# A change to a kernel

A Trainium2 kernel in raw Bass. Each change is traced through the code before it is run; then its result is given, and at the end why.

## The inputs

The reference program's inputs, by name, type and shape:

~~~text
x: float32 [16, 112, 256]
ctx_1024: float32 [16, 375, 256]
fside_BxSxS2_0: float32 [16, 112, 375]
mask_BxSxS2_ik1: int32 [16, 112, 375]
g_xattn: float32 [1]
g_ffn: float32 [1]
L0_xattn_wq_k: float32 [256, 256]
L0_xattn_wq_b: float32 [256]
L0_xattn_wk_k: float32 [256, 256]
L0_xattn_wk_b: float32 [256]
L0_xattn_wv_k: float32 [256, 256]
L0_xattn_wv_b: float32 [256]
L0_xattn_wo_k: float32 [256, 256]
L0_xattn_wo_b: float32 [256]
L0_ffn_norm_weight: float32 [256]
L0_ffn_router_w: float32 [8, 256]
L0_ffn_sw1: float32 [256, 1024]
L0_ffn_sb1: float32 [1024]
L0_ffn_sw2: float32 [1024, 256]
L0_ffn_sb2: float32 [256]
L0_ffn_ew1: float32 [8, 256, 1024]
L0_ffn_eb1: float32 [8, 1024]
L0_ffn_ew2: float32 [8, 1024, 256]
L0_ffn_eb2: float32 [8, 256]
~~~

## The kernel

This version passes the check below. Parts that the changes do not touch are left out, as marked.

~~~python
from contextlib import ExitStack
import concourse.bass as bass
from concourse import mybir
F32, F16, I32 = mybir.dt.float32, mybir.dt.float16, mybir.dt.int32
ALU = mybir.AluOpType
ACT = mybir.ActivationFunctionType
AX = mybir.AxisListType
P = 128
B, S, D = 16, 112, 256
S2, H = 375, 16
DH = D // H
T = B * S
NT = T // P
NTP = 8
KC = 3
KP = S2 // KC
ND = D // P
E, F = 8, 1024
NF = F // P
W2_CUTS = 4
TILE = 256
ST = T // TILE
RT = (2 * T + E * (TILE - 1)) // TILE
ZEROS = B - 4
# ... lines 25 to 33 stand in the diff
BIAS_TILES = 2
LEAD = 3
QB = 4
QC = B // QB
Q_TILES = [range(-(-c * QB * S // P), -(-(c + 1) * QB * S // P)) for c in range(QC)]
FIRST, OTHERS = slice(0, Q_TILES[0].stop), slice(Q_TILES[0].stop, NT)
W_ORDER = (1, 0, 2, 3)
HI, LO = 0, 1
PASSES = ((HI, HI), (HI, LO), (LO, HI))
QUAD = 4
ORDER = [h + d for h in range(0, H, 2 * QUAD) for d in (0, 2, 4, 6, 1, 3, 5, 7)]
SLOT = 64
STACK = 3 * DH
PAIR = SLOT + STACK
# ... lines 48 to 54 stand in the diff
                   sw1, sb1, sw2, sb2, ew1, eb1, ew2, eb2, out):
    x_rows = x.rearrange("b s d -> (b s) d")
# ... lines 57 to 64 stand in the diff
        def sem(name):
            return st.enter_context(nc.semaphore(name))
        x_sb = sb("x_sb", [P, NT, D], F32)
        xnT = sb("xnT", [P, 2, ND, T], F16)
        oT = xnT
        x2T = xnT
# ... lines 71 to 77 stand in the diff
        qb = qb_words.bitcast(F16).rearrange("p (a j e t) -> p a j e t", a=2, j=H // 2, e=2)
# ... lines 79 to 85 stand in the diff
        kT = sb("kT", [P, 2, ND, S2], F16)
        ctx_in = sb("ctx_in", [KP, 2, KC, D], F32)
        ctx_pair = sb("ctx_pair", [KP, 2, KC, D], F16)
        ctxT = sb("ctxT", [P, 2, ND, S2P], F16)
        mask_in = sb("mask_in", [S, 2, S2], I32)
        neg = sb("neg", [S, 2, S2], F32)
        gp_in = sb("gp_in", [S, 2, S2], F32)
        gpT = sb("gpT", [KP, 2, KC, S], F32)
        probs_all = sb("probs", [P, PROBS * S2], F32)
        probs = probs_all[0:S].rearrange("p (n k) -> p n k", n=PROBS)
        XT = 2 * ND * TILE
        xT = probs_all[:, :].bitcast(F16)[:, 0:2 * XT]
# ... lines 98 to 103 left out
        wpair = sb("wpair", [P, 4, 2, ND, D], F16)
# ... lines 105 to 108 left out
        bv_high = sb("bv_high", [BV_ROWS[1] + 1, D], F16)
        bv_rows = sb("bv_rows", [P, D], F16)
        bv_ones = sb("bv_ones", [P, P], F16)
# ... lines 112 to 117 left out
        routerT = sb("routerT", [P, 2, ND, E], F16)
        gates = sb("gates", [P, 2], F32)
        ident = sb("ident", [P, P], F32)
        ident16 = sb("ident16", [P, P], F16)
        tri = sb("tri", [P, P], F16)
        ones16 = sb("ones16", [P, P], F16)
        stats = sb("stats", [P, NT, 6], F32)
        mv = sb("mv", [P, NT, 2], F32)
        nrm = sb("nrm", [P, 8, NT], F32)
        rt = sb("rt", [P, 6, NT, E], F32)
        order = sb("order", [P, E], F32)
        before = sb("before", [P, 2, NTP + NT, E], F32)
        top = sb("top", [P, 10, NT], F32)
        count16 = sb("count16", [P, 3, NT, E], F16)
        est = sb("est", [P, 6, E + E], F32)
# ... lines 133 to 141 stand in the diff
        wstage = w2s[:, :, :].rearrange("p (n c) d -> p n c d", n=4)
        b1_in = w1s[0:E + 1, 0]
        w1 = sb("w1", [P, 2, 2, ND, F], F16)
        w2 = sb("w2", [P, 2, 2, NF, D], F16)
        PAD = 2 * DH
        values_pad = [w[0:KP, 1].rearrange("p a n c -> p (a n c)").bitcast(F32)[:, 0:KC * (H + 1) * PAD].rearrange(
            "p (c n) -> p c n", c=KC) for w in (w1, w2)]
# ... lines 149 to 155 stand in the diff
        in_small, in_bias = sem("in_small"), sem("in_bias")
        in_ctx = [sem(f"in_ctx{p}") for p in range(2)]
        in_mask = [sem(f"in_mask{p}") for p in range(2)]
        in_gp = [sem(f"in_gp{p}") for p in range(2)]
        consts = sem("consts")
        dve_step, act_step = sem("dve_step"), sem("act_step")
        dve_ask, act_ask, act_gave = sem("dve_ask"), sem("act_ask"), sem("act_gave")
        w_hi, w_lo = sem("w_hi"), sem("w_lo")
        small_T, small_out = sem("small_T"), sem("small_out")
# ... lines 165 to 182 left out
        z_done = sem("z_done")
        gap_zero, pad_zero, sent_zero, sum_zero = sem("gap_zero"), sem("pad_zero"), sem("sent_zero"), sem("sum_zero")
        cnt_made, rank_mm, slot_made, tiles_made, scattered = (
            sem("cnt_made"), sem("rank_mm"), sem("slot_made"), sem("tiles_made"), sem("scattered"))
        in_w1, in_w2 = sem("in_w1"), sem("in_w2")
        in_b2 = sem("in_b2")
        sb2_added = sem("sb2_added")
        w1_hi, w1_lo, w2_hi, w2_lo = sem("w1_hi"), sem("w1_lo"), sem("w2_hi"), sem("w2_lo")
        xT_in, words_sent = sem("xT_in"), sem("words_sent")
# ... lines 192 to 199 stand in the diff
            return ps[0:rows, n, 0:cols]
        POOL_HEADS = (2, 6, 8, 12)
        NPOOL, NDVE = len(POOL_HEADS), H - len(POOL_HEADS)
        def by_pool(n):
            return sum(m <= n for m in POOL_HEADS)
        def by_dve(n):
            return n + 1 - by_pool(n)
        def turned_ctx(k):
            return ps[:, PR[k], 0:KC * P].bitcast(F16).rearrange("p (a c n) -> p a c n", a=2, c=KC)
# ... lines 209 to 211 left out
        def _(sp):
            w_of = (wq, wk, wv, wo)
            def load_x(n):
                tiles = slice(Q_TILES[n].start, Q_TILES[n].stop)
                rows = slice(tiles.start * P, tiles.stop * P)
                sp.dma_start(x_sb[:, tiles], x_rows[rows].rearrange("(i p) d -> p i d", p=P)).then_inc(in_x[n], 16)
            def load_attention_weights(n):
                sp.dma_start(wstage[:, n], w_of[n].rearrange("(c p) n -> p c n", p=P)).then_inc(in_w[n], 16)
            def load_context(b, p):
                sp.dma_start(ctx_in[:, p], ctx[bass.ds(b, 1)].rearrange("a (c p) d -> p (a c) d", p=KP)).then_inc(in_ctx[p], 16)
            def load_mask(b, p):
                sp.dma_start(mask_in[:, p], mask[bass.ds(b, 1)].rearrange("a q k -> q (a k)")).then_inc(in_mask[p], 16)
            def load_group_prob(b, p):
                sp.dma_start(gp_in[:, p], gp[bass.ds(b, 1)].rearrange("a q k -> q (a k)")).then_inc(in_gp[p], 16)
# ... lines 226 to 251 left out
            def store_keys(b, m):
                high, low = sp.compute_val(7 * b + 3 + m), sp.compute_val(2 * b + 1 + m)
# ... lines 254 to 256 left out
                heads = k_scratch[bass.ds(b, 1), m * H // ND:(m + 1) * H // ND].rearrange("a h r k -> (a h) r k")
                for n, c in enumerate(K_PARTS):
                    sp.dma_start(heads[:, n * DH:(n + 1) * DH], kT[:, c, m]).then_inc(k_out[m], 16)
            def stack_keys(b, p, m):
                stored = sp.compute_val(48 * b + 48)
                sp.wait_ge(in_x[0], 16)
                sp.wait_ge(k_out[m], stored)
                heads = k_scratch[bass.ds(b, 1), m * H // ND:(m + 1) * H // ND].rearrange("a h r k -> (a h) r k")
                for par in range(2):
                    lo, pairs = par * SLOT, slice(m * H // 2 // ND, (m + 1) * H // 2 // ND)
# ... lines 267 to 276 left out
            def store_queries(c):
                cols = slice(c * QB * S, (c + 1) * QB * S)
# ... lines 279 to 283 left out
            def load_queries(b, p):
                for par in range(2):
                    sp.dma_start(qb[par * SLOT:par * SLOT + STACK, p, :, par, 0:S],
                                 q_scratch[:, :, bass.ds(b * S, S)].rearrange("(j e) r t -> e r j t", e=2)[par]).then_inc(q_in[p], 16)
            store_queries(0)
            for m in range(ND):
                store_keys(0, m)
            sp.wait_ge(gap_zero, 2)
            sp.wait_ge(q_out[0], 96)
            load_queries(0, 0)
            for m in range(ND):
                stack_keys(0, 0, m)
# ... lines 296 to 302 stand in the diff
                sp.wait_ge(ctx_lo, next_t)
                load_context(t + 2, p)
            def next_mask(t, p):
                next_t = sp.compute_val(t + 1)
                sp.wait_ge(in_x[0], 16)
                sp.wait_ge(neg_made, next_t)
                load_mask(t + 2, p)
            def step(t, p, more=True):
                if not (isinstance(t, int) and t == 0):
                    turned, used, scored = sp.compute_val(7 * t), sp.compute_val(NPOOL * t), sp.compute_val(H * t)
# ... lines 313 to 350 left out
            step(B - 2, 0, False)
            sp.wait_ge(w1_lo, 1)
            sp.wait_ge(w2_lo, 1)
            load_up(0)
            load_down(0)
            sp.wait_ge(av_made, H // QUAD * B + AT_FREE)
            sp.dma_start(b2_bc, eb2.partition_broadcast(P)).then_inc(in_b2, 16)
            load_up(1)
            load_down(1)
# ... lines 360 to 373 stand in the diff
                first = end
                if e + 2 < E:
                    load_up(e + 2)
                    load_down(e + 2)
                end = sp.value_load(tile_of[0:1, e + 1:e + 2], min_val=e + 1, max_val=RT)
                with sp.Fori(first, end) as r:
                    used, landed, named = sp.compute_val(NF * r + NF * (ST + 1)), sp.compute_val(16 * r + 32), sp.compute_val(2 * r + 1)
                    sp.wait_ge(in_x[0], 16)
                    sp.wait_ge(h_mm, used)
                    sp.wait_ge(in_x[0], 16)
# ... lines 384 to 390 stand in the diff
            sp.wait_ge(xT_in, turned)
            sp.wait_ge(in_x[0], 16)
            sp.wait_ge(words_sent, sent)
# ... lines 394 to 408 stand in the diff
            pool.wait_ge(consts, 1)
            pool.affine_select(out=ident[:, :], in_=ident[:, :], compare_op=ALU.not_equal, fill=1.0,
                               base=0, pattern=[[-1, P]], channel_multiplier=1).then_inc(consts, 1)
            pool.wait_ge(consts, 2)
            pool.tensor_copy(ident16[:, :], ident[:, :]).then_inc(consts, 1)
            pool.memset(ones16[:, :], 1.0).then_inc(consts, 1)
            pool.wait_ge(consts, 4)
            for w in (w1, w2):
                pool.memset(w[:, 1].rearrange("p a n c -> p (a n c)").bitcast(F32), 0.0).then_inc(pad_zero, 1)
# ... lines 418 to 428 left out
            def make_neg(b, p, n):
                loaded = pool.compute_val(16 * n)
                pool.wait_ge(consts, 4)
                pool.wait_ge(in_mask[p], loaded)
                pool.tensor_scalar(neg[:, p], mask_in[:, p], 1.0e9, -1.0e9, ALU.mult, ALU.add).then_inc(neg_made, 1)
            def context_high(b, p, n, turned, chunks):
                loaded = pool.compute_val(16 * n)
# ... lines 436 to 440 left out
            def context_low(b, p):
                now = pool.compute_val(KC * b + KC)
                pool.wait_ge(consts, 4)
                pool.wait_ge(ctx_hi, now)
                pool.tensor_tensor(ctx_pair[:, LO], ctx_in[:, p], ctx_pair[:, HI], ALU.subtract).then_inc(ctx_lo, 1)
            context_high(0, 0, 1, None, slice(0, KC))
            context_low(0, 0)
            make_neg(0, 0, 1)
            context_high(1, 1, 1, ND, slice(0, KC))
            context_low(1, 1)
# ... lines 451 to 457 stand in the diff
                               base=0, pattern=[[-1, P]], channel_multiplier=1).then_inc(consts, 1)
            for e in range(E):
# ... lines 460 to 467 stand in the diff
                if loaded is not None:
                    loaded = pool.compute_val(16 * loaded)
                    pool.wait_ge(in_gp[p], loaded)
                pool.wait_ge(exp_made, now)
                pool.tensor_tensor(probs[:, n % PROBS], probs[:, n % PROBS], gp_in[:, p], ALU.mult).then_inc(gp_times, 1)
            def spread_inverse(t):
                now = pool.compute_val(t + 1)
                pool.wait_ge(consts, 4)
                pool.wait_ge(ri_made, now)
                if not (isinstance(t, int) and t == 0):
                    turned = pool.compute_val(t)
                    pool.wait_ge(rT_mm, turned)
                pool.tensor_copy(rrow[:, :, :], rinv[:, :].unsqueeze(2).to_broadcast([S, H, DH])).then_inc(rr_made, 1)
            def split_out(t):
                read, now = pool.compute_val(t + 1 + O_FREE), pool.compute_val(t + 1)
                cols = bass.ds(t * S, S)
# ... lines 484 to 489 left out
            def step(t, p, own, ahead, more=True, last=False, first=False):
                if more:
                    turned = pool.compute_val(7 * t + 9)
                for k, n in enumerate(POOL_HEADS):
# ... lines 494 to 496 left out
                    if k == 0 and not last:
                        done = pool.compute_val(H * t + SC_FREE)
# ... lines 499 to 501 left out
                    if k == 1 and more:
                        context_high(t + 2, p, own + 1, turned, slice(0, KC))
# ... lines 504 to 507 left out
                    if not more:
                        part = (k + (len(POOL_HEADS) if last else 0)) * BIAS_TILES
                        if part < NT:
                            tiles = slice(part, min(part + BIAS_TILES, NT))
                            pool.tensor_tensor(x_sb[:, tiles], x_sb[:, tiles],
                                               bo_bc[:, :].unsqueeze(1).to_broadcast([P, tiles.stop - part, D]), ALU.add).then_inc(resid, 1)
# ... lines 514 to 524 left out
            split_out(B - 1)
            pool.wait_ge(w1_hi, 1)
            pool.tensor_tensor(w1[:, 0, LO], w1s[:, :, :], w1[:, 0, HI], ALU.subtract).then_inc(w1_lo, 1)
            pool.wait_ge(w2_hi, 1)
            pool.tensor_tensor(w2[:, 0, LO], w2s[:, :, :], w2[:, 0, HI], ALU.subtract).then_inc(w2_lo, 1)
            def split_down(n, p):
                pool.wait_ge(in_w2, 16 * n + 16)
                for k in range(W2_CUTS):
                    cut = slice(k * NF // W2_CUTS, (k + 1) * NF // W2_CUTS)
                    pool.tensor_copy(w2[:, p, HI, cut], w2s[:, cut]).then_inc(w2_hi, 1)
# ... lines 535 to 550 stand in the diff
                end = pool.value_load(tile_of[0:1, e + 1:e + 2], min_val=e + 1, max_val=RT)
                if e + 1 < E:
                    summed = pool.compute_val(2 * first + 2 * ST)
                    pool.wait_ge(consts, 4)
# ... lines 555 to 566 stand in the diff
                act.wait_ge(in_w[n], 16)
                act.activation(wpair[:, n, HI], wstage[:, n], ACT.Copy, scale=0.25 if n == 0 else 1.0).then_inc(w_hi, 1)
            def turned_high(tiles):
                for i in tiles:
                    act.wait_ge(xn_T, i + 1)
                    act.activation(xnT[:, HI, :, i * P:(i + 1) * P], bank(i % 4, P, D).rearrange("p (c t) -> p c t", c=ND),
                                   ACT.Copy).then_inc(xn_hi, 1)
            def queries_high(c):
                for m in range(ND):
# ... lines 576 to 605 left out
            act.wait_ge(dve_ask, 1)
            act.activation(nrm[:, 1, FIRST], nrm[:, 0, FIRST], ACT.Sqrt).then_inc(act_gave, 1)
            weights_high(W_ORDER[1])
            act.wait_ge(small_T, 1)
            act.activation(bcol[:, 0:2], bank(PR[0], P, 4)[:, 0:2], ACT.Copy, scale=0.25).then_inc(small_out, 1)
# ... lines 611 to 615 left out
            act.wait_ge(dve_ask, 2)
            act.activation(nrm[:, 1, OTHERS], nrm[:, 0, OTHERS], ACT.Sqrt).then_inc(act_gave, 1)
# ... lines 618 to 636 left out
            act.activation(gates[:, :], gates[:, :], ACT.Tanh).then_inc(act_gave, 1)
# ... lines 638 to 642 left out
            def step(t, p, first=False, t_next=True, t_after=True):
                act.wait_ge(rr_made, t + 1)
                for n in range(H):
                    act.wait_ge(sc_read, 16 * t + n + 1 + SC_FREE)
                    act.activation(probs[:, n % PROBS], probs[:, n % PROBS], ACT.Exp, bias=negmax[:, p, n:n + 1], scale=-1.0,
# ... lines 648 to 669 left out
            act.wait_ge(dve_ask, 3)
            act.activation(nrm[:, 1], nrm[:, 0], ACT.Sqrt).then_inc(act_gave, 1)
            def turned(i):
                act.wait_ge(n2_T, i + 1)
                act.activation(x2T[:, :, :, i * P:(i + 1) * P].rearrange("p a c t -> p (a c) t"),
                               ps[:, i % 4, 0:D].bitcast(F16).rearrange("p (c t) -> p c t", t=P), ACT.Copy).then_inc(n2_Ts, 1)
            act.wait_ge(root_made, 1)
            for i in range(NT):
                act.wait_ge(n2_made, i + 1)
                act.activation(xpair[:, i, 0:D], xn2[:, i], ACT.Copy, scale=nrm[:, 2, i:i + 1]).then_inc(n2_hi, 1)
# ... lines 680 to 684 left out
                act.wait_ge(in_w1, 16 * n + 16)
                act.activation(w1[:, p, HI], w1s[:, :, :], ACT.Copy).then_inc(w1_hi, 1)
            def activate(i, e):
                for f in range(NF):
                    act.wait_ge(h_mm, NF * i + (f | 1) + 1)
                    act.activation(hid32[:, f], ps[:, f // 2 % 4, f % 2 * TILE:(f % 2 + 1) * TILE], ACT.Relu,
                                   bias=b1[:, f, e:e + 1]).then_inc(h_relu, 1)
                    if f % 2 == 1:
                        two = slice(f - 1, f + 1)
# ... lines 694 to 703 stand in the diff
            end = act.value_load(tile_of[0:1, 0:1], min_val=0, max_val=RT)
            for e in range(E):
                first = end
                if e + 1 < E:
                    split_high(e + 2, e % 2)
                end = act.value_load(tile_of[0:1, e + 1:e + 2], min_val=e + 1, max_val=RT)
                with act.Fori(first, end) as r:
                    activate(r + ST, e)
        @block.tensor
        def _(pe):
# ... lines 714 to 716 left out
            def turn_x(tiles):
                for i in tiles:
# ... lines 719 to 919 left out
            for i in range(NT):
# ... lines 921 to 924 left out
                for c in range(2 * ND):
                    mm = pe.transpose(ps[:, i % 4, 0:D].bitcast(F16)[:, c * P:(c + 1) * P], xpair[:, i, c * P:(c + 1) * P], ident16[:, :])
# ... lines 927 to 931 left out
            def hidden(p, rows):
                for f in range(NF):
                    parts = [(w, a, k) for k in range(ND) for w, a in PASSES]
                    for j, (w, a, k) in enumerate(parts):
                        mm = pe.matmul(ps[:, f // 2 % 4, f % 2 * TILE:(f % 2 + 1) * TILE], w1[:, p, w, k, f * P:(f + 1) * P],
                                       rows(a, k), start=(j == 0), stop=(j == len(parts) - 1))
                    mm.then_inc(h_mm, 1)
            def results(i, p):
                halves = range(TILE // P)
                for f in range(NF):
                    if f % 2 == 0:
                        pe.wait_ge(h_split, (NF // 2) * i + f // 2 + 1)
                    for a in halves:
                        if f == 0:
                            pe.wait_ge(y_made, 2 * i + a + 1)
# ... lines 947 to 951 left out
            def shared_tile(i):
                hidden(0, lambda a, k: x2T[:, a, k, bass.ds(i * TILE, TILE)])
# ... lines 954 to 966 left out
            with pe.Fori(1, ST - 1) as i:
                shared_tile(i)
            shared_tile(ST - 1)
            pe.wait_ge(tiles_made, 1)
            for e in range(E):
# ... lines 972 to 975 left out
                with pe.Fori(first, end) as r:
                    at = [pe.compute_val((r & 1) * XT + j * TILE) for j in range(2 * ND)]
                    turned = pe.compute_val(16 * r + 16)
                    pe.wait_ge(consts, 3)
                    pe.wait_ge(xT_in, turned)
                    hidden(p, lambda a, k: xT[:, bass.ds(at[a * ND + k], TILE)])
                    pe.wait_ge(w2_lo, 1 + W2_CUTS * (e + 1))
                    results(r + ST, p)
        @block.vector
        def _(dve):
            steps = [0]
            def then(ins):
                steps[0] += 1
                ins.then_inc(dve_step, 1)
                dve.wait_ge(dve_step, steps[0])
            def inverse_root(gave, some):
                dve.wait_ge(act_gave, gave)
                then(dve.reciprocal(nrm[:, 3, some], nrm[:, 1, some]))
                then(dve.tensor_tensor(nrm[:, 3, some], nrm[:, 3, some], nrm[:, 0, some], ALU.mult))
                then(dve.tensor_tensor(nrm[:, 3, some], nrm[:, 3, some], nrm[:, 1, some], ALU.add))
                then(dve.tensor_scalar(nrm[:, 3, some], nrm[:, 3, some], 0.5, None, ALU.mult))
                then(dve.reciprocal(nrm[:, 2, some], nrm[:, 3, some]))
            def take_stats(tiles):
                for i in tiles:
                    last = dve.bn_stats(stats[:, i], x_sb[:, i])
                then(last)
                for i in tiles:
                    last = dve.bn_aggr(mv[:, i], stats[:, i])
                then(last)
            dve.wait_ge(in_x[0], 16)
            take_stats(Q_TILES[0])
            dve.tensor_scalar(nrm[:, 0, FIRST], mv[:, FIRST, 1], LN_EPS, None, ALU.add).then_inc(dve_ask, 1)
            def weights_low(n):
                dve.wait_ge(w_hi, W_ORDER.index(n) + 1)
                if n == 0:
                    dve.scalar_tensor_tensor(wpair[:, 0, LO], wstage[:, 0], 0.25, wpair[:, 0, HI], ALU.mult, ALU.subtract).then_inc(w_lo, 1)
                else:
                    dve.tensor_tensor(wpair[:, n, LO], wstage[:, n], wpair[:, n, HI], ALU.subtract).then_inc(w_lo, 1)
            def norm_x(tiles):
                for i in tiles:
                    if i >= NX:
                        dve.wait_ge(xn_T, i - NX + 1)
                    dve.tensor_scalar(xn[:, i % NX], x_sb[:, i], mv[:, i, 0:1], nrm[:, 2, i:i + 1], ALU.subtract, ALU.mult).then_inc(xn_made, 1)
            def turned_low(tiles):
                for i in tiles:
                    dve.wait_ge(xn_hi, i + 1)
                    cols = slice(i * P, (i + 1) * P)
                    dve.tensor_tensor(xnT[:, LO, :, cols], bank(i % 4, P, D).rearrange("p (c t) -> p c t", c=ND),
                                      xnT[:, HI, :, cols], ALU.subtract).then_inc(xn_lo, 1)
            def queries_low(c):
                for m in range(ND):
                    dve.wait_ge(q_hi, ND * c + m + 1)
                    cols = slice(c * QB * S, (c + 1) * QB * S)
                    dve.scalar_tensor_tensor(qT[:, LO, m, cols], bank(OB[m], P, QB * S), bcol[:, m:m + 1], qT[:, HI, m, cols],
                                             ALU.add, ALU.subtract).then_inc(q_lo, 1)
            def keys_low(b, m):
                dve.wait_ge(prep_act, 7 * b + 3 + m)
                dve.scalar_tensor_tensor(kT[:, LO, m], bank(PR[m], P, S2), bcol[:, 2 + m:3 + m], kT[:, HI, m],
                                         ALU.add, ALU.subtract).then_inc(prep_lo, 1)
# ... lines 1035 to 1042 left out
            dve.tensor_scalar(nrm[:, 0, OTHERS], mv[:, OTHERS, 1], LN_EPS, None, ALU.add).then_inc(dve_ask, 1)
# ... lines 1044 to 1062 left out
            dve.wait_ge(act_gave, 3)
            dve.tensor_scalar(bo_bc[:, :], bo_bc[:, :], gates[:, 0:1], None, ALU.mult).then_inc(bo_made, 1)
# ... lines 1065 to 1068 left out
            def mask_scores(t, n, p):
                if n == 0:
                    dve.wait_ge(neg_made, t + 1)
                head = dve.compute_val(16 * t + n + 1)
# ... lines 1073 to 1075 left out
                dve.tensor_tensor_reduce(probs[:, n % PROBS], bank(SC[n % 2], S, S2), neg[:, p], -1.0, BIG, ALU.add, ALU.min,
                                         negmax[:, p, n:n + 1]).then_inc(sc_read, 1)
            def weigh(t, n, p):
                dve.wait_ge(pt_made, 16 * t + n + 1 + PROBS_FREE)
                dve.wait_ge(av_made, H // QUAD * t + n // QUAD - 1 + AT_FREE)
                dve.tensor_tensor(probsT[:, n % AT], bank(PT[n % 2], KP, KC * S).rearrange("p (c q) -> p c q", c=KC),
                                  gpT[:, p], ALU.mult).then_inc(pt_read, 1)
# ... lines 1083 to 1087 left out
            def divide(t, p):
# ... lines 1089 to 1092 left out
                dve.tensor_tensor(o32[:, :, :], bank(OB[p], P, ND * S).rearrange("p (c q) -> p c q", c=ND), rT[:, :, :],
                                  ALU.mult).then_inc(o_read, 1)
# ... lines 1095 to 1117 left out
            for i in range(NT):
# ... lines 1119 to 1121 left out
                dve.scalar_tensor_tensor(x_sb[:, i], bank(OB[i % 2], P, D), gates[:, 0:1], x_sb[:, i], ALU.mult, ALU.add).then_inc(x2_made, 1)
                if i >= 1:
                    dve.wait_ge(x2_made, i)
                    dve.bn_stats(stats[:, i - 1], x_sb[:, i - 1])
            dve.wait_ge(x2_made, NT)
            then(dve.bn_stats(stats[:, NT - 1], x_sb[:, NT - 1]))
            for i in range(NT):
                last = dve.bn_aggr(mv[:, i], stats[:, i])
            then(last)
            then(dve.tensor_scalar(nrm[:, 4], mv[:, :, 1], LN_EPS, RMS_EPS, ALU.add, ALU.mult))
            dve.tensor_tensor(nrm[:, 0], nrm[:, 4], mv[:, :, 1], ALU.add).then_inc(dve_ask, 1)
            def center(tiles):
                for i in tiles:
                    dve.scalar_tensor_tensor(xn2[:, i], x_sb[:, i], mv[:, i, 0:1], nw_bc[:, :], ALU.subtract, ALU.mult).then_inc(n2_made, 1)
            center(range(2))
            inverse_root(4, slice(0, NT))
            dve.sem_inc(root_made, 1)
            center(range(2, NT))
            for i in range(NT):
                dve.wait_ge(n2_hi, i + 1)
# ... lines 1142 to 1148 stand in the diff
            def choose(src, n):
                then(dve.tensor_reduce(top[:, n], src, AX.X, ALU.max))
                then(dve.tensor_tensor(rt[:, 3], src, spread(top[:, n]), ALU.is_equal))
                then(dve.tensor_tensor(rt[:, 3], rt[:, 3], order[:, :].unsqueeze(1).to_broadcast([P, NT, E]), ALU.mult))
                then(dve.tensor_reduce(top[:, 2 + n], rt[:, 3], AX.X, ALU.max))
                then(dve.tensor_tensor(rt[:, n], rt[:, 3], spread(top[:, 2 + n]), ALU.is_equal))
            def running(buf, n, pad, steps):
                for k in range(steps):
                    src, to = buf(k % 2), buf((k + 1) % 2)
                    then(dve.tensor_tensor(to[:, pad:pad + n], src[:, pad:pad + n], src[:, pad - 2 ** k:pad - 2 ** k + n], ALU.add))
            choose(logit, 0)
            then(dve.scalar_tensor_tensor(rt[:, 2], rt[:, 0], -BIG, logit, ALU.mult, ALU.add))
            choose(rt[:, 2], 1)
            then(dve.tensor_tensor(before[:, 0, NTP:NTP + NT], rt[:, 0], rt[:, 1], ALU.add))
            then(dve.tensor_copy(count16[:, 0], before[:, 0, NTP:NTP + NT]))
            running(lambda k: before[:, k], NT, NTP, 4)
# ... lines 1165 to 1170 stand in the diff
                then(dve.tensor_scalar(est_i[:, 1, :], est_i[:, 0, :], TILE.bit_length() - 1, None, ALU.arith_shift_right))
                then(dve.tensor_copy(est[:, 0, E:2 * E], est_i[:, 1, :]))
                running(lambda k: est[:, k], E, E, 3)
                dve.tensor_copy(tile_of[:, 0:E + 1], est[:, 1, E - 1:2 * E]).then_inc(tiles_made, 1)
                then(dve.tensor_scalar(est[:, 4, 0:E], est[:, 1, E - 1:2 * E - 1], float(TILE), None, ALU.mult))
                then(dve.tensor_tensor(rt[:, 4], bank(PR[1], P, NT * E).rearrange("p (i e) -> p i e", e=E),
                                       est[:, 4, 0:E].unsqueeze(1).to_broadcast([P, NT, E]), ALU.add))
# ... lines 1178 to 1184 stand in the diff
                    two = slice(2 * g, 2 * g + 2)
                    dve.wait_ge(h_hi, (NF // 2) * i + g + 1)
                    dve.tensor_tensor(hid[:, LO, two], hid32[:, two], hid[:, HI, two], ALU.subtract).then_inc(h_split, 1)
            def split_up_low(n, p):
                dve.wait_ge(w1_hi, n + 1)
                dve.tensor_tensor(w1[:, p, LO], w1s[:, :, :], w1[:, p, HI], ALU.subtract).then_inc(w1_lo, 1)
            def shared_tile(i):
                split_hidden(i)
                two = bass.ds(2 * i, 2)
                dve.tensor_tensor(x_sb[:, two], x_sb[:, two], sb2_bc[:, :].unsqueeze(1).to_broadcast([P, 2, D]), ALU.add).then_inc(sb2_added, 1)
                dve.wait_ge(sb2_added, i + 1)
                for a in range(TILE // P):
                    dve.wait_ge(y_mm, 2 * i + a + 1)
                    row = bass.ds(2 * i + a, 1)
                    dve.scalar_tensor_tensor(x_sb[:, row].rearrange("p a d -> p (a d)"), ps[:, 4 + a, 0:D], gates[:, 1:2],
                                             x_sb[:, row].rearrange("p a d -> p (a d)"), ALU.mult, ALU.add).then_inc(y_made, 1)
            def weigh_pairs():
                dve.wait_ge(act_gave, 5)
                then(dve.tensor_scalar(top[:, 6:8], top[:, 6:8], 1.0, None, ALU.add))
                then(dve.reciprocal(top[:, 6:8], top[:, 6:8]))
                then(dve.tensor_tensor(top[:, 8], top[:, 6], top[:, 7], ALU.add))
# ... lines 1206 to 1219 stand in the diff
            dve.wait_ge(in_b2, 16)
            dve.wait_ge(tiles_made, 1)
            end = dve.value_load(tile_of[0:1, 0:1], min_val=0, max_val=RT)
            for e in range(E):
                first = end
                if e + 1 < E:
                    split_up_low(e + 2, e % 2)
                end = dve.value_load(tile_of[0:1, e + 1:e + 2], min_val=e + 1, max_val=RT)
                with dve.Fori(first, end) as r:
# ... lines 1229 to 1245 stand in the diff
        'L0_ffn_ew1', 'L0_ffn_eb1', 'L0_ffn_ew2', 'L0_ffn_eb2']
_OUTS = [((B, S, D), 'float32')]
def kernel(**inputs):
    import numpy as _np
    import concourse.bacc as _bacc
    from concourse import mybir as _mybir
    from concourse.bass_utils import run_bass_kernel_spmd as _run
    nc = _bacc.Bacc("TRN2", target_bir_lowering=False, num_devices=1)
    arrays, args = {}, []
    for name in _INS:
        a = _np.ascontiguousarray(inputs[name])
        arrays[f"in_{name}_dram"] = a
        args.append(nc.dram_tensor(f"in_{name}_dram", a.shape, _mybir.dt.from_np(a.dtype), kind="ExternalInput").ap())
    for i, (shape, dtype) in enumerate(_OUTS):
        dt = _mybir.dt.from_np(_np.dtype(dtype))
        args.append(nc.dram_tensor(f"out_{i}_dram", shape, dt, kind="ExternalOutput").ap())
# ... lines 1262 to 1265 left out
~~~

## The check

Each version is built for the chip and then run in the instruction-level simulator with its race detector on. The run must end, and the outputs must be finite and agree with the reference within bounds. A version can fail by a data race, a semaphore race, a deadlock, NaN or inf, wrong values, a read of memory that it has not written, or a refusal by the build. The simulator fills memory that was never written with NaN and refuses most reads of bytes that still belong to an earlier tile.

## Change 1, to the kernel above

~~~diff
--- before.py
+++ after.py
@@ -25,9 +25,10 @@
 ZT = -(-(RT + 2) // ZEROS)
 ROWS = ZT * ZEROS * TILE
 assert ROWS >= (RT + 2) * TILE
-RW = 2 * D + 4
-YPAD = 4
-YROWS = YPAD + 2 * T
+WORDS = 4
+RW = 2 * D + 2 * WORDS
+YPAD = TILE
+YROWS = YPAD + T
 SMALLS = 10
 PROBS = 8
 PREP = 4
@@ -48,7 +49,7 @@
 AT = 2 * QUAD
 S2P = KC * P
 Q_PARTS, K_PARTS = (HI, LO, HI), (HI, HI, LO)
-BACK = 2
+OUT_PARTS = 2
 LN_EPS, RMS_EPS = 1e-5, 1e-8
 BIG = 3.0e38
 def flamingo_block(nc, x, ctx, gp, mask, g_xattn, g_ffn, wq, bq, wk, bk, wv, bv, wo, bo, nw, router,
@@ -57,8 +58,9 @@
     out_rows = out.rearrange("b s d -> (b s) d")
     k_scratch = nc.dram_tensor("k_scratch", (B, H, STACK, S2), F16, kind="Internal").ap()
     q_scratch = nc.dram_tensor("q_scratch", (H, STACK, T), F16, kind="Internal").ap()
-    x_sent = nc.dram_tensor("x_sent", (ROWS, RW), F16, kind="Internal").ap()
-    y_back = nc.dram_tensor("y_back", (YROWS, D), F32, kind="Internal").ap()
+    x_sent = nc.dram_tensor("x_sent", (ROWS, RW // 2), I32, kind="Internal").ap()
+    x_halves, x_words = x_sent.bitcast(F16), x_sent.bitcast(F32)
+    y_sum = nc.dram_tensor("y_sum", (YROWS, D), F32, kind="Internal").ap()
     with ExitStack() as st:
         def sb(name, shape, dt):
             return st.enter_context(nc.sbuf_tensor(name, shape, dt))
@@ -71,7 +73,8 @@
         qT_all = sb("qT", [P, max(2 * ND * T, NT * RW)], F16)
         qT = qT_all[:, 0:2 * ND * T].rearrange("p (a b t) -> p a b t", a=2, b=ND)
         xpair = qT_all[:, 0:NT * RW].rearrange("p (i c) -> p i c", i=NT)
-        xwords = qT_all[:, 0:NT * RW].bitcast(F32).rearrange("p (i c) -> p i c", i=NT)[:, :, D:D + 2]
+        xrows = qT_all[:, 0:NT * RW].bitcast(I32).rearrange("p (i c) -> p i c", i=NT)
+        xwords = qT_all[:, 0:NT * RW].bitcast(F32).rearrange("p (i c) -> p i c", i=NT)[:, :, D:D + WORDS]
         arena = sb("arena", [P, H // 2 * T // 2], F32)
         QW = 2 * H * P // 2
         qb_words = arena[:, 0:QW]
@@ -79,7 +82,6 @@
         probsT = arena[0:KP, QW:QW + AT * KC * S].rearrange("p (n c q) -> p n c q", n=AT, c=KC)
         hid32 = arena[:, 0:NF * TILE].rearrange("p (f n) -> p f n", f=NF)
         hid = arena[:, NF * TILE:2 * NF * TILE].bitcast(F16).rearrange("p (a f n) -> p a f n", a=2, f=NF)
-        back = arena[:, 0:NT * 2 * D].rearrange("p (i c d) -> p i c d", i=NT, c=2)
         xn2 = arena[:, 0:NT * D].rearrange("p (i d) -> p i d", i=NT)
         kst_all = sb("kst", [P, H * S2], F16)
         kst = kst_all[:, :].rearrange("p (a j k) -> p a j k", a=2, j=H // 2)
@@ -133,9 +135,10 @@
         est_i = sb("est_i", [P, 2, E], I32)
         tile_of = sb("tile_of", [P, E + 2], I32)
         token_row = sb("token_row", [P, NT], I32)
-        words_in = sb("words_in", [P, TILE // P, RW - 2 * D], F16)
-        words = words_in[:, :, :].bitcast(F32)
+        words = sb("words", [P, TILE // P, WORDS], F32)
         dest = sb("dest", [P, TILE // P], I32)
+        pad_row = sb("pad_row", [P, TILE // P], I32)
+        share = sb("share", [P, 3, TILE // P], F32)
         slots = sb("slots", [P, 2, NT], I32)
         w1s = sb("w1s", [P, ND, F], F32)
         w2s = sb("w2s", [P, NF, D], F32)
@@ -149,7 +152,7 @@
         xn = w1[:, 0].rearrange("p a c f -> p (a c f)").bitcast(F32).rearrange("p (i d) -> p i d", d=D)
         NX = 2 * ND * F // 2 // D
         y_sb = sb("y_sb", [P, TILE // P, D], F32)
-        zero = y_sb[:, :, :].rearrange("p a d -> p (a d)").bitcast(F16)
+        zero = y_sb[:, :, :].rearrange("p a d -> p (a d)").bitcast(I32)
         ps = st.enter_context(nc.psum_tensor("ps", [P, 8, 512], F32))
         SC, PT, OB, PR = (0, 1), (2, 3), (4, 5), (6, 7)
         in_x, in_w = [sem(f"in_x{n}") for n in range(QC)], [sem(f"in_wa{n}") for n in range(4)]
@@ -192,8 +195,7 @@
         h_mm, h_relu, h_hi, h_split = sem("h_mm"), sem("h_relu"), sem("h_hi"), sem("h_split")
         y_mm, y_made, y_out = sem("y_mm"), sem("y_made"), sem("y_out")
         word_made, dest_cmp = sem("word_made"), sem("dest_cmp")
-        back_in = [sem(f"back_in{n}") for n in range(NT // BACK)]
-        mixed, out_done = sem("mixed"), sem("out_done")
+        y_scaled, share_made, sum_in, out_done = sem("y_scaled"), sem("share_made"), sem("sum_in"), sem("out_done")
         block = st.enter_context(nc.Block())
         SC_FREE, PROBS_FREE, PT_FREE, AT_FREE, O_FREE, Y_FREE = 2, PROBS, 2, 2, 2, 16 * TILE // P
         def bank(n, rows, cols):
@@ -296,7 +298,7 @@
             sp.wait_ge(sent_zero, 1)
             def send_zeros(t):
                 sp.dma_start(x_sent[bass.ds(t * ZT * TILE, ZT * TILE)].rearrange("(a p) c -> p a c", p=P),
-                             zero[:, 0:RW].unsqueeze(1).to_broadcast([P, ZT * TILE // P, RW])).then_inc(z_done, 16)
+                             zero[:, 0:RW // 2].unsqueeze(1).to_broadcast([P, ZT * TILE // P, RW // 2])).then_inc(z_done, 16)
             def next_context(t, p):
                 next_t = sp.compute_val(t + 1)
                 sp.wait_ge(in_x[0], 16)
@@ -360,14 +362,16 @@
             def load_turned(r):
                 to = sp.compute_val((r & 1) * XT)
                 sp.dma_start_transpose(xT[:, bass.ds(to, XT)].rearrange("p (k n) -> p k n", n=TILE),
-                                       x_sent[bass.ds(r * TILE, TILE), 0:2 * D]).then_inc(xT_in, 16)
+                                       x_halves[bass.ds(r * TILE, TILE), 0:2 * D]).then_inc(xT_in, 16)
             def load_words(r):
-                sp.dma_start(words_in[:, :, :], x_sent[bass.ds(r * TILE, TILE), 2 * D:RW].rearrange("(a p) c -> p a c", p=P)).then_inc(words_sent, 16)
+                sp.dma_start(words[:, :, :], x_words[bass.ds(r * TILE, TILE), D:RW // 2].rearrange("(a p) c -> p a c", p=P)).then_inc(words_sent, 16)
             sp.wait_ge(scattered, 16 * 2 * NT)
             load_turned(0)
             load_words(0)
             sp.wait_ge(xT_in, 16)
             load_turned(1)
+            sp.wait_ge(y_made, 2 * ST + 2)
+            sp.dma_start(y_sum[YPAD:YROWS].rearrange("(i p) d -> p i d", p=P), x_sb[:, :, :]).then_inc(sum_in, 16)
             sp.wait_ge(tiles_made, 1)
             end = sp.value_load(tile_of[0:1, 0:1], min_val=0, max_val=RT)
             for e in range(E):
@@ -384,7 +388,7 @@
                     sp.wait_ge(xT_in, landed)
                     load_turned(r + 2)
                     sp.wait_ge(in_x[0], 16)
-                    sp.wait_ge(dest_cmp, named)
+                    sp.wait_ge(share_made, named)
                     load_words(r + 1)
             turned, sent = sp.compute_val(end * 16 + 32), sp.compute_val(end * 16 + 16)
             sp.wait_ge(in_x[0], 16)
@@ -394,15 +398,11 @@
             done = sp.compute_val(end * Y_FREE + Y_FREE)
             sp.wait_ge(in_x[0], 16)
             sp.wait_ge(y_out, done)
-            for n in range(NT // BACK):
-                sp.dma_start(back[:, n * BACK:(n + 1) * BACK].rearrange("p i c d -> p i (c d)"),
-                             y_back[YPAD + n * BACK * 2 * P:YPAD + (n + 1) * BACK * 2 * P].rearrange("(i p c) d -> p i (c d)", p=P, c=2)
-                             ).then_inc(back_in[n], 16)
-            for n in range(NT // BACK):
-                sp.wait_ge(mixed, (n + 1) * BACK)
-                rows, tiles = slice(n * BACK * P, (n + 1) * BACK * P), slice(n * BACK, (n + 1) * BACK)
-                sp.dma_start(out_rows[rows].rearrange("(i p) d -> p i d", p=P), x_sb[:, tiles]).then_inc(out_done, 16)
-            sp.wait_ge(out_done, 16 * NT // BACK)
+            rows = T // OUT_PARTS
+            for n in range(OUT_PARTS):
+                sp.dma_start(out_rows[n * rows:(n + 1) * rows].rearrange("(p r) d -> p (r d)", p=P),
+                             y_sum[YPAD + n * rows:YPAD + (n + 1) * rows].rearrange("(p r) d -> p (r d)", p=P)).then_inc(out_done, 16)
+            sp.wait_ge(out_done, 16 * OUT_PARTS)
         @block.gpsimd
         def _(pool):
             pool.memset(ident[:, :], 0.0).then_inc(consts, 1)
@@ -451,7 +451,7 @@
             pool.memset(zero, 0.0).then_inc(sent_zero, 1)
             pool.wait_ge(sent_zero, 1)
             for a in range(TILE // P):
-                pool.dma_start(y_back[2 * a:2 * a + 2], y_sb[0:2, 0]).then_inc(y_out, 16)
+                pool.dma_start(y_sum[2 * a:2 * a + 2], y_sb[0:2, 0]).then_inc(y_out, 16)
             pool.memset(tri[:, :], 0.0).then_inc(consts, 1)
             pool.wait_ge(consts, 5)
             pool.affine_select(out=tri[:, :], in_=tri[:, :], compare_op=ALU.is_ge, fill=1.0,
@@ -460,8 +460,9 @@
                 pool.memset(order[:, e:e + 1], float(E - e)).then_inc(sum_zero, 1)
             pool.memset(before[:, :, :, :], 0.0).then_inc(sum_zero, 1)
             pool.memset(est[:, :, :], 0.0).then_inc(sum_zero, 1)
-            pool.iota(token_row[:, :], [[2 * P, NT]], base=YPAD, channel_multiplier=2).then_inc(sum_zero, 1)
-            pool.wait_ge(sum_zero, E + 3)
+            pool.iota(token_row[:, :], [[P, NT]], base=YPAD, channel_multiplier=1).then_inc(sum_zero, 1)
+            pool.iota(pad_row[:, :], [[P, TILE // P]], base=0, channel_multiplier=1).then_inc(sum_zero, 1)
+            pool.wait_ge(sum_zero, E + 4)
             def times_group_prob(t, n, p, loaded=None):
                 now = pool.compute_val(H * t + n + 1)
                 pool.wait_ge(consts, 4)
@@ -535,16 +536,17 @@
                     pool.wait_ge(w2_hi, 2 + W2_CUTS * (n - 1) + k)
                     pool.tensor_tensor(w2[:, p, LO, cut], w2s[:, cut], w2[:, p, HI, cut], ALU.subtract).then_inc(w2_lo, 1)
             pool.tensor_copy(xwords[:, :, 0], token_row[:, :]).then_inc(word_made, 1)
-            pool.wait_ge(word_made, 2)
+            pool.wait_ge(word_made, 3)
             pool.wait_ge(n2_lo, NT)
             pool.wait_ge(slot_made, 1)
             pool.wait_ge(z_done, 16 * ZEROS)
             for i in range(NT):
                 for j in range(2):
                     pool.indirect_dma_start(x_sent[:, :], bass.IndirectOffsetOnAxis(ap=slots[:, j, i:i + 1], axis=0),
-                                            xpair[:, i], None).then_inc(scattered, 16)
+                                            xrows[:, i], None).then_inc(scattered, 16)
             pool.wait_ge(h_split, NF // 2 * (ST - 2))
             split_down(1, 1)
+            pool.wait_ge(sum_in, 16)
             pool.wait_ge(tiles_made, 1)
             for e in range(E):
                 first = pool.value_load(tile_of[0:1, e:e + 1], min_val=e, max_val=RT)
@@ -555,12 +557,12 @@
                     pool.wait_ge(y_mm, summed)
                     split_down(e + 2, e % 2)
                 with pool.Fori(first, end) as r:
-                    made = pool.compute_val(2 * r + 2 * ST + 4)
+                    made = pool.compute_val(2 * r + 2)
                     pool.wait_ge(consts, 4)
-                    pool.wait_ge(y_made, made)
+                    pool.wait_ge(y_scaled, made)
                     for a in range(TILE // P):
-                        pool.indirect_dma_start(y_back[:, :], bass.IndirectOffsetOnAxis(ap=dest[:, a:a + 1], axis=0),
-                                                y_sb[:, a], None).then_inc(y_out, 16)
+                        pool.indirect_dma_start(y_sum[:, :], bass.IndirectOffsetOnAxis(ap=dest[:, a:a + 1], axis=0),
+                                                y_sb[:, a], None, compute_op=ALU.add).then_inc(y_out, 16)
         @block.scalar
         def _(act):
             def weights_high(n):
@@ -694,10 +696,10 @@
                         act.wait_ge(h_relu, NF * i + f + 1)
                         act.activation(hid[:, HI, two], hid32[:, two], ACT.Copy).then_inc(h_hi, 1)
             activate(0, E)
+            act.wait_ge(dve_ask, 4)
+            act.activation(top[:, 6:8], top[:, 6:8], ACT.Exp, scale=-1.0).then_inc(act_gave, 1)
             split_high(1, 1)
             activate(1, E)
-            act.wait_ge(dve_ask, 4)
-            act.activation(top[:, 6:8], top[:, 6:8], ACT.Exp, scale=-1.0).then_inc(act_gave, 1)
             with act.Fori(2, ST) as i:
                 activate(i, E)
             act.wait_ge(tiles_made, 1)
@@ -1142,7 +1144,7 @@
                 dve.scalar_tensor_tensor(xpair[:, i, D:2 * D], xn2[:, i], nrm[:, 2, i:i + 1], xpair[:, i, 0:D],
                                          ALU.mult, ALU.subtract).then_inc(n2_lo, 1)
             dve.wait_ge(rl_mm, NT)
-            dve.wait_ge(sum_zero, E + 3)
+            dve.wait_ge(sum_zero, E + 4)
             logit = ps[:, PR[1], P:P + NT * E].rearrange("p (i e) -> p i e", e=E)
             def spread(col):
                 return col.unsqueeze(2).to_broadcast([P, NT, E])
@@ -1165,6 +1167,7 @@
             then(dve.tensor_copy(count16[:, 1], before[:, 0, NTP - 1:NTP - 1 + NT]))
             dve.tensor_copy(count16[:, 2, 0], before[:, 0, NTP + NT - 1]).then_inc(cnt_made, 1)
             dve.tensor_copy(xwords[:, :, 1], top[:, 2]).then_inc(word_made, 1)
+            dve.tensor_copy(top[:, 6:8], top[:, 0:2]).then_inc(dve_ask, 1)
             def place_pairs():
                 dve.wait_ge(rank_mm, 2)
                 then(dve.tensor_scalar(est_i[:, 0, :], ps[:, PR[1], NT * E:(NT + 1) * E], 1.0, float(TILE - 1), ALU.max, ALU.add))
@@ -1178,7 +1181,6 @@
                 then(dve.tensor_tensor(rt[:, 2:4], rt[:, 0:2], rt[:, 4].unsqueeze(1).to_broadcast([P, 2, NT, E]), ALU.mult))
                 then(dve.tensor_reduce(top[:, 4:6], rt[:, 2:4], AX.X, ALU.add))
                 dve.tensor_copy(slots[:, :, :], top[:, 4:6]).then_inc(slot_made, 1)
-                dve.tensor_copy(top[:, 6:8], top[:, 0:2]).then_inc(dve_ask, 1)
             dve.sem_inc(y_made, 2)
             def split_hidden(i):
                 for g in range(NF // 2):
@@ -1206,14 +1208,15 @@
                 then(dve.tensor_scalar(top[:, 8], top[:, 8], 1e-6, None, ALU.add))
                 then(dve.reciprocal(top[:, 9], top[:, 8]))
                 then(dve.tensor_scalar(top[:, 9], top[:, 9], gates[:, 1:2], None, ALU.mult))
-                then(dve.tensor_tensor(top[:, 6:8], top[:, 6:8], top[:, 9].unsqueeze(1).to_broadcast([P, 2, NT]), ALU.mult))
+                dve.tensor_tensor(xwords[:, :, 2:4], top[:, 6:8].rearrange("p c i -> p i c"),
+                                  top[:, 9].unsqueeze(2).to_broadcast([P, NT, 2]), ALU.mult).then_inc(word_made, 1)
             then(dve.tensor_scalar(sb2_bc[:, :], sb2_bc[:, :], gates[:, 1:2], None, ALU.mult))
             shared_tile(0)
             place_pairs()
+            weigh_pairs()
             shared_tile(1)
             split_up_low(1, 1)
             shared_tile(2)
-            weigh_pairs()
             with dve.Fori(3, ST) as i:
                 shared_tile(i)
             dve.wait_ge(z_done, 16 * ZEROS)
@@ -1229,17 +1232,19 @@
                     split_hidden(r + ST)
                     dve.wait_ge(words_sent, 16 * r + 16)
                     dve.wait_ge(y_out, r * Y_FREE + Y_FREE)
-                    dve.scalar_tensor_tensor(dest[:, :], words[:, :, 1], float(E - e), words[:, :, 0], ALU.not_equal, ALU.add).then_inc(dest_cmp, 1)
-                    dve.wait_ge(dest_cmp, 2 * r + 1)
-                    dve.tensor_scalar(dest[:, 1:2], dest[:, 1:2], 2.0, None, ALU.max).then_inc(dest_cmp, 1)
+                    dve.tensor_tensor(dest[:, :], words[:, :, 0], pad_row[:, :], ALU.max).then_inc(dest_cmp, 1)
+                    dve.scalar_tensor_tensor(share[:, 0], words[:, :, 1], float(E - e), words[:, :, 2], ALU.is_equal, ALU.mult)
+                    dve.scalar_tensor_tensor(share[:, 1], words[:, :, 1], float(E - e), words[:, :, 3], ALU.not_equal, ALU.mult).then_inc(share_made, 1)
+                    dve.wait_ge(share_made, 2 * r + 1)
+                    dve.tensor_tensor(share[:, 2], share[:, 0], share[:, 1], ALU.add).then_inc(share_made, 1)
                     for a in range(TILE // P):
                         dve.wait_ge(y_mm, 2 * r + 2 * ST + a + 1)
                         dve.tensor_tensor(y_sb[:, a], ps[:, 4 + a, 0:D], b2_bc[:, e], ALU.add).then_inc(y_made, 1)
-            for i in range(NT):
-                if i % BACK == 0:
-                    dve.wait_ge(back_in[i // BACK], 16)
-                then(dve.scalar_tensor_tensor(x_sb[:, i], back[:, i, 0], top[:, 6, i:i + 1], x_sb[:, i], ALU.mult, ALU.add))
-                dve.scalar_tensor_tensor(x_sb[:, i], back[:, i, 1], top[:, 7, i:i + 1], x_sb[:, i], ALU.mult, ALU.add).then_inc(mixed, 1)
+                    for a in range(TILE // P):
+                        if a == 0:
+                            dve.wait_ge(share_made, 2 * r + 2)
+                        dve.wait_ge(y_made, 2 * r + 2 * ST + a + 3)
+                        dve.tensor_scalar(y_sb[:, a], y_sb[:, a], share[:, 2, a:a + 1], None, ALU.mult).then_inc(y_scaled, 1)
 _INS = ['x', 'ctx_1024', 'fside_BxSxS2_0', 'mask_BxSxS2_ik1', 'g_xattn', 'g_ffn', 'L0_xattn_wq_k', 'L0_xattn_wq_b',
         'L0_xattn_wk_k', 'L0_xattn_wk_b', 'L0_xattn_wv_k', 'L0_xattn_wv_b', 'L0_xattn_wo_k', 'L0_xattn_wo_b',
         'L0_ffn_norm_weight', 'L0_ffn_router_w', 'L0_ffn_sw1', 'L0_ffn_sb1', 'L0_ffn_sw2', 'L0_ffn_sb2',
~~~

### Trace

1. The hunks, in order.
   - Constants: `WORDS = 4`, `RW` 516→520, `YPAD` 4→256, `YROWS = YPAD + T`; `OUT_PARTS` replaces `BACK`.
   - DRAM: `x_sent` becomes I32 with F16 and F32 views; `y_back` gives way to `y_sum`.
   - SBUF: `xrows` and a wider `xwords`; `back` removed; `words`, `pad_row`, `share` added; `zero` as I32.
   - Semaphores: `y_scaled, share_made, sum_in` in; `back_in`, `mixed` out.
   - SP: zeros, transposes and words through the new views; `x_sb` stored to `y_sum`; output copied DRAM to DRAM.
   - Pool: the seed DMAs go to `y_sum`, two iotas, `word_made` 3, wait on `sum_in`, scatter with `compute_op=ALU.add`.
   - Act: `dve_ask` 4 served earlier. DVE: `weigh_pairs` moved, `dest`, `share` and scaling in the loop, final mix removed.

2. Row geometry. 520 halves is 260 words, 1040 bytes. `xwords` takes words 256:260. `qT_all` grows from max(7168, 7224) to max(7168, 7280) halves, about 112 bytes; the other new tiles are tens of bytes. `zero` has 512 I32 words, so `zero[:, 0:RW // 2]` fits. `load_words` reads words 256:260 into `[P, 2, 4]`, and the transpose reads halves 0:512. The shapes agree.

3. Who fills the four words before `pool.wait_ge(word_made, 3)`? Pool copies `token_row` to column 0, DVE copies `top[:, 2]` to column 1, and `weigh_pairs` writes 2:4. Each carries one increment, so 3 means all of them. Word 0 is 256 + 128i + p, at most 2047, exact in F32.

4. Does the moved `weigh_pairs` stall? DVE copies `top[:, 0:2]` to `top[:, 6:8]` with the fourth `dve_ask`, before `shared_tile(0)`. Act serves it after `activate(0, E)` and gives the fifth `act_gave` (FIRST, OTHERS, Tanh, Sqrt, Exp). DVE runs `shared_tile(0)`, `place_pairs`, then waits `act_gave` 5. Act needs only tile 0's `h_mm` and buffers before that point. DVE next does `shared_tile(1)` and `split_up_low(1, 1)`; Act's `split_high(1, 1)` and `activate(1, E)` follow the Exp. No cycle appears in the printed lines. The copy's source was completed through `then`.

5. Base sums. SP waits `y_made >= 2 * ST + 2`: the initial 2 plus two per shared tile, so with ST = 7 it is 16 and every `x_sb` update is finished. No later printed line writes `x_sb`. The store adds 16 to `sum_in`, and Pool waits for it before its loop. SP reaches this store after `scattered`, which needs `word_made` 3, `slot_made`, `n2_lo` and `z_done`; none depends on the store. Shared tiles use weight slot 0, already loaded.

6. Expert loop, r = 0. `y_out >= 32` covers the two seed DMAs. `dest` is written, then `share[:, 0]`, then `share[:, 1]` with `share_made` 1, which DVE awaits before adding them; `share_made` becomes 2. The Trainium skill calls VectorE strict FIFO, so `share_made` 1 also follows the two earlier reads of `words`, and SP may load the next words at `2 * r + 1`. `y_made` reaches 2ST + 3 and 2ST + 4, matching `2 * r + 2 * ST + a + 3`. The scalings take `y_scaled` to 2, and Pool waits 2.

   r = 1: `y_out >= 64` holds only after both scatters of r = 0, so `dest` and `y_sb` are free. At a middle trip, r = 5, the targets are `y_out` 192, `share_made` 11 and 12, `y_scaled` 12. At the last, r = end − 1, DVE leaves `y_scaled` at 2·end and SP waits `end * 32 + 32` before the output copy. PE's wait on `y_made` `2 * i + a + 1` still means the bank has been read.

7. Is the weight right? `words[:, :, 1]` is E minus the first choice. Equal selects word 2, otherwise word 3. Both carry the gate through `top[:, 9]`. For a zero row, word 1 is 0, never E − e (1 to 8), so `share` is 0 + 1·0 = 0. The forms are an immediate scalar, and a `[P, 1]` pointer in the final scaling; all operands lie in SBUF.

8. Can two accumulates lose an addend? The Trainium skill warns that an accumulating DMA reads its destination and writes later with nothing holding the bytes. Within a tile all real rows are one expert's, and one token chooses an expert at most once. Padding rows get `pad_row` = 128a + p, distinct over both halves. Across tiles the `y_out` wait in step 6 finishes tile r before tile r + 1 is scattered. So neither duplicate indices nor overlap arises.

9. The accumulate also reads its target: who wrote those rows? Rows 256:2048 come from the `x_sb` store. Rows below 256 come only from `y_sum[2 * a:2 * a + 2]` for a in 0, 1, which is rows 0 to 3. `y_sum` is a new name, so an unchanged left-out line cannot write it. Rows 4 to 255 have no writer before the first accumulate.

   Are they reached? `dest` is the maximum of word 0 and `pad_row`; a padding slot has word 0 equal to 0 from `send_zeros`, so its target is its own position. Each expert's region is rounded up to 256 rows, from `ALU.max, ALU.add` with 255 and the shift. Unless every count is a nonzero multiple of 256, some last tile has padding. With 200 pairs in a tile, positions 200 to 255 address rows 200 to 255. Each does NaN + 0, and NaN goes back to DRAM.

   Before the change the write to padding was plain, so it read nothing.

10. Does the NaN reach the output? The copy reads `y_sum[YPAD:]` in two parts of 896 rows, 7 per partition, starting at row 256. It does not include the padding rows. The NaN therefore turns up on the way, in the accumulate itself, and not in `out`. Whether the simulator inspects an accumulating DMA's destination read is not visible in the code.

11. Weighing. The semaphores, weights, row overlap and output copy close. The open place is the accumulate into `y_sum` rows 4 to 255, which no line initialises although memory starts as NaN; almost any routing meets it on every schedule. The likeliest failure is NaN on the way, with a report of an unwritten read as the other form. The version would pass if only the final output were examined, so the forecast is a moderate lean to failure.

Verdict before the run: it produces NaN or inf (chance of passing: 42 in 100).

### Result

The version passed the check. It also gave the right result on a Trainium2 chip.

## Why change 1 passed

A near version produced NaN or inf:

~~~text
NonfiniteError: qT has 6 nan elements, 0.009014423076923078%
~~~

From that version to this one (the hunks that bear on the fault; 2 others are left out):

~~~diff
--- before.py
+++ after.py
@@ -59,5 +59,6 @@
     k_scratch = nc.dram_tensor("k_scratch", (B, H, STACK, S2), F16, kind="Internal").ap()
     q_scratch = nc.dram_tensor("q_scratch", (H, STACK, T), F16, kind="Internal").ap()
-    x_sent = nc.dram_tensor("x_sent", (ROWS, RW), F16, kind="Internal").ap()
+    x_sent = nc.dram_tensor("x_sent", (ROWS, RW // 2), I32, kind="Internal").ap()
+    x_halves, x_words = x_sent.bitcast(F16), x_sent.bitcast(F32)
     y_sum = nc.dram_tensor("y_sum", (YROWS, D), F32, kind="Internal").ap()
     with ExitStack() as st:
@@ -73,4 +74,5 @@
         qT = qT_all[:, 0:2 * ND * T].rearrange("p (a b t) -> p a b t", a=2, b=ND)
         xpair = qT_all[:, 0:NT * RW].rearrange("p (i c) -> p i c", i=NT)
+        xrows = qT_all[:, 0:NT * RW].bitcast(I32).rearrange("p (i c) -> p i c", i=NT)
         xwords = qT_all[:, 0:NT * RW].bitcast(F32).rearrange("p (i c) -> p i c", i=NT)[:, :, D:D + WORDS]
         arena = sb("arena", [P, H // 2 * T // 2], F32)
@@ -134,6 +136,5 @@
         tile_of = sb("tile_of", [P, E + 2], I32)
         token_row = sb("token_row", [P, NT], I32)
-        words_in = sb("words_in", [P, TILE // P, RW - 2 * D], F16)
-        words = words_in[:, :, :].bitcast(F32)
+        words = sb("words", [P, TILE // P, WORDS], F32)
         dest = sb("dest", [P, TILE // P], I32)
         pad_row = sb("pad_row", [P, TILE // P], I32)
@@ -362,7 +363,7 @@
                 to = sp.compute_val((r & 1) * XT)
                 sp.dma_start_transpose(xT[:, bass.ds(to, XT)].rearrange("p (k n) -> p k n", n=TILE),
-                                       x_sent[bass.ds(r * TILE, TILE), 0:2 * D]).then_inc(xT_in, 16)
+                                       x_halves[bass.ds(r * TILE, TILE), 0:2 * D]).then_inc(xT_in, 16)
             def load_words(r):
-                sp.dma_start(words_in[:, :, :], x_sent[bass.ds(r * TILE, TILE), 2 * D:RW].rearrange("(a p) c -> p a c", p=P)).then_inc(words_sent, 16)
+                sp.dma_start(words[:, :, :], x_words[bass.ds(r * TILE, TILE), D:RW // 2].rearrange("(a p) c -> p a c", p=P)).then_inc(words_sent, 16)
             sp.wait_ge(scattered, 16 * 2 * NT)
             load_turned(0)
@@ -543,5 +544,5 @@
                 for j in range(2):
                     pool.indirect_dma_start(x_sent[:, :], bass.IndirectOffsetOnAxis(ap=slots[:, j, i:i + 1], axis=0),
-                                            xpair[:, i], None).then_inc(scattered, 16)
+                                            xrows[:, i], None).then_inc(scattered, 16)
             pool.wait_ge(h_split, NF // 2 * (ST - 2))
             split_down(1, 1)
~~~

The riskiest place is the row that carries two kinds of data. `xpair` rows hold halves followed by four F32 words, and `weigh_pairs` now fills words 2:4 with arbitrary fractions. Cut into halves, the low 16 bits of such a word can have all F16 exponent bits set, which reads as NaN unless the ten mantissa bits are all zero.

The near version scattered `xpair[:, i]`, an F16 view, into an F16 `x_sent`. Its message counts 6 NaN in `qT` as 0.009014423%, so 66560 elements were checked: 128 × 520, exactly one `xpair[:, i]`. Two weights on 128 partitions give 256 low halves, and about 1 in 32 random patterns is NaN, near 8. The message names no instruction; the scatter is the only printed one that reads all 520 halves of an `xpair[:, i]`, as the transposes read 128 columns each.

This version sends the same bytes as `xrows[:, i]` (I32) into an I32 `x_sent`, then reads halves through `x_halves` only at `0:2 * D` and words through `x_words`. No printed read through an F16 view meets a weight.

The earlier kernel scattered F16 too, but its words were small integers, whose halves never form an F16 NaN. The deciding rule, that the float source a scatter reads is examined for NaN, comes from the message. No run shows the near version on a chip.

The trace in hindsight. The forecast of step 11 went wrong; it rests on the `NaN + 0` of step 9 and the NaN "on the way" of step 10, which no run shows. Step 10 is right that the output copy leaves the padding rows out, and step 9 is right that no printed line initialises `y_sum` rows 4 to 255 before the accumulate reads them. Step 11 turned that into a failure, assuming the checker reports this read, although step 10 had called that not visible. The code showed containment: padding goes to `pad_row`, below `YPAD`, and the output copy starts at `y_sum[YPAD + n * rows:`. The passing version still has these unseeded rows. The pass shows only that the check did not object; whether DRAM held NaN or the destination read went unexamined is not shown.

Step 2 closed the row with "The shapes agree" and never asked which dtype reads the weights' bits. The new `xrows` and `x_sent` as I32, beside weights written to `xwords[:, :, 2:4]`, pointed at that question. The counts in steps 2 to 6 hold on recount.

To carry over. When a change packs arbitrary F32 values into rows also viewed as F16, check the dtype of every operand that moves those bytes, since the checker can read half a float as NaN. Follow unseeded accumulator rows to the output before forecasting a failure from them.
